# A change to a kernel

A Trainium2 kernel in raw Bass. Each change is traced through the code before it is run; then its result is given, and at the end why.

## The inputs

The reference program's inputs, by name, type and shape:

~~~text
L0_attn_q: float32 [1, 2048, 128]
L0_attn_W_query: float32 [16, 128, 8]
L0_attn_W_key: float32 [16, 128, 8]
L0_attn_W_val: float32 [16, 128, 8]
L0_attn_W_out: float32 [16, 8, 128]
L0_ffn_slot_init: float32 [64, 128]
L0_ffn_slot_scale: float32 [64, 1]
L0_ffn_w1: float32 [64, 256]
L0_ffn_b1: float32 [64]
L0_ffn_w2: float32 [64, 64]
L0_ffn_b2: float32 [64]
L0_ffn_gru_wih: float32 [384, 128]
L0_ffn_gru_whh: float32 [384, 128]
L0_ffn_gru_bih: float32 [384]
L0_ffn_gru_bhh: float32 [384]
L0_ffn_wv: float32 [128, 128]
L0_ffn_bv: float32 [128]
L0_ffn_wo: float32 [128, 128]
L0_ffn_bo: float32 [128]
L0_ffn_tau: float32 [1]
L0_c: float32 [1, 128]
L0_wmod: float32 [128, 768]
L1_attn_Wq: float32 [128, 128]
L1_attn_Wk: float32 [128, 128]
L1_attn_Wv: float32 [128, 128]
L1_attn_Wb: float32 [128]
L1_attn_ln_g: float32 [128]
L1_attn_ln_b: float32 [128]
L1_ffn_gate_w: float32 [64, 128]
L1_ffn_gate_b: float32 [64]
L1_ffn_expert_w: float32 [64, 128, 128]
L1_ffn_expert_b: float32 [64, 128]
L1_c: float32 [1, 128]
L1_wmod: float32 [128, 768]
L2_attn_Wr: float32 [128, 128]
L2_attn_Wk: float32 [128, 128]
L2_attn_Wv: float32 [128, 128]
L2_attn_Wo: float32 [128, 128]
L2_attn_W1: float32 [512, 128]
L2_attn_b1: float32 [512]
L2_attn_W2: float32 [128, 512]
L2_attn_b2: float32 [128]
L2_attn_ln1_g: float32 [128]
L2_attn_ln1_b: float32 [128]
L2_attn_ln2_g: float32 [128]
L2_attn_ln2_b: float32 [128]
L2_ffn_CB: float32 [128, 128]
L2_ffn_SCB: float32 [128]
L2_ffn_bias: float32 [128]
L2_c: float32 [1, 128]
L2_wmod: float32 [128, 768]
L3_attn_wq: float32 [128, 128]
L3_attn_wk: float32 [128, 128]
L3_attn_wv: float32 [128, 128]
L3_attn_wgq: float32 [128, 64]
L3_attn_wgk: float32 [128, 64]
L3_attn_wgv: float32 [128, 64]
L3_attn_r_out_w: float32 [64, 128]
L3_attn_gate_local_w: float32 [16, 8]
L3_attn_gate_remote_w: float32 [16, 8]
L3_attn_w_out: float32 [128, 128]
L3_ffn_centroids: float32 [8, 128]
L3_ffn_ln_g: float32 [128]
L3_ffn_ln_b: float32 [128]
L3_ffn_w1: float32 [8, 128, 512]
L3_ffn_b1: float32 [8, 512]
L3_ffn_w2: float32 [8, 512, 128]
L3_ffn_b2: float32 [8, 128]
L3_c: float32 [1, 128]
L3_wmod: float32 [128, 768]
~~~

## The kernel

This version passes the check below. Parts that the changes do not touch are left out, as marked.

~~~python
from contextlib import ExitStack
from itertools import accumulate
import numpy as np
import concourse.bass as bass
from concourse import mybir
F32 = mybir.dt.float32
BF16 = mybir.dt.bfloat16
I32 = mybir.dt.int32
U32 = mybir.dt.uint32
ALU = mybir.AluOpType
ACT = mybir.ActivationFunctionType
AX_X = mybir.AxisListType.X
P = 128
S = 2048
NT = S // P
BANK = 512
NC4 = S // BANK
LN_EPS = 1e-5
SHIFT_A, SCALE_A, GATE_A, SHIFT_B, SCALE_B, GATE_B = range(6)
class Chain:
    def __init__(self, eng, sem):
        self.eng, self.sem, self.n = eng, sem, 0
    def mark(self, ins):
        self.n += 1
        return ins.then_inc(self.sem, 1)
    def wait(self):
        self.eng.wait_ge(self.sem, self.n)
# ... lines 28 to 38 left out
    def sb(self, name, shape, dt=F32):
        return self.ctx.enter_context(self.nc.sbuf_tensor(f"{self.name}_{name}", shape, dt))
    def ps(self, name, shape, dt=F32):
        return self.ctx.enter_context(self.nc.psum_tensor(f"{self.name}_{name}", shape, dt))
    def sem(self, name):
        return self.nc.alloc_semaphore(f"{self.name}_{name}")
# ... lines 45 to 48 left out
        self.done, self.all = st.sem(f"{stage}_loaded"), 16 * len(names)
# ... lines 50 to 56 left out
def bcast(ap, *shape):
    return ap.broadcast_to(list(shape))
def c4(j):
    return slice(j * BANK, (j + 1) * BANK)
def c1(t):
    return slice(t * P, (t + 1) * P)
# ... lines 63 to 65 left out
        mm = pe.matmul(ps_cols[:, n:n + 1], wmod[:, c1(j)], g.silu[:, layer:layer + 1], start=True, stop=True)
    mm.then_inc(done, 1)
    for half in range(2):
        pe.matmul(ps_rows[:, half, 0:384], g.silu_rep[:, layer, :], wmod[:, 384 * half:384 * half + 384], start=True,
                  stop=True).then_inc(done, 1)
def mod_copies(act, g, layer, ps_cols, ps_rows, done):
    act.wait_ge(done, 1)
    at = 6 * layer
    for n, which, one in ((0, SHIFT_A, 0.0), (2, SCALE_A, 1.0)):
        act.activation(g.mod_cols[:, at + which:at + which + 4:3], ps_cols[:, n:n + 2], ACT.Identity, bias=one)
    for half in range(2):
# ... lines 77 to 83 left out
def stage_setup(nc, d, g):
    with Stage(nc, "setup") as st:
# ... lines 86 to 99 left out
        def load_x(eng, j):
            eng.dma_start(g.x[:, 4 * j:4 * j + 4, :],
                          d["x"][c4(j), :].rearrange("(t p) f -> p t f", p=P)).then_inc(x_loaded[j], 16)
        with st.block() as block:
# ... lines 104 to 111 left out
            def _(act):
                for j in (0, 2):
                    load_x(act, j)
                act.dma_start(g.ident[:], d["ident"]).then_inc(ident_loaded, 16)
# ... lines 116 to 146 left out
        link = Chain(pool, self.step)
# ... lines 148 to 155 left out
def spread_of_tokens(dve, link, g, mv, var, std, rstd, corr, var_ready, std_ready):
    for t in range(NT):
        link.mark(dve.bn_aggr(mv[:, t, :], g.stats[:, t, :]))
    link.wait()
# ... lines 160 to 166 left out
def stage_norm_affine(nc, g, name, src, out, gain, add_of, next_mod=None):
# ... lines 168 to 209 left out
def stage_norm(nc, g, name, src, normed, turned=None, scale_col=None, shift_col=None, beside=None, next_mod=None,
               gating=None):
# ... lines 212 to 269 left out
    for _ in range(products):
        pe.matmul(bank[:, 0:P], g.ident[:], g.ident[:], start=True, stop=True)
class Norm:
    def __init__(self, st, g, src, normed, scale_col, shift_col):
        self.g, self.src, self.normed, self.scale_col, self.shift_col = g, src, normed, scale_col, shift_col
# ... lines 275 to 288 left out
    def normalise(self, dve, tiles):
        for t in tiles:
            dve.tensor_scalar(self.normed[:, t, :], self.src[:, t, :], self.mv[:, t, 0:1], self.rstd[:, t:t + 1],
                              ALU.subtract, ALU.mult).then_inc(self.tile_normed, 1)
# ... lines 293 to 325 left out
L0_H, L0_K = 16, 8
GROUP = 4
SPLITS_Q = (0, 0, 1, 0, 1, 2)
SPLITS_K = (0, 1, 0, 2, 1, 0)
HEAD_BUFS = 3
HALF_ROWS = 64
TERMS = 6 * L0_K
WITH_MAX = TERMS + 3
MASK_BIG = -1e30
LOWEST = float(np.finfo(np.float32).min)
def splits_of(link, eng, parts, rest, full, done):
    link(eng.tensor_copy(parts[0], full))
    rest_parts(link, eng, parts, rest, full, done)
def rest_parts(link, eng, parts, rest, full, done):
    link(eng.tensor_tensor(rest, full, parts[0], ALU.subtract))
    link(eng.tensor_copy(parts[1], rest))
    eng.tensor_tensor(parts[2], rest, parts[1], ALU.subtract).then_inc(done, 1)
def stage_project_parts(nc, loads, w_name, g, layer, name, V_aug, qp, kp, q=None, drams=(), stored=None, beside=None,
                        rows_of_part=None):
    CHUNKS = 2 * NC4
    with Stage(nc, name) as st:
# ... lines 347 to 361 left out
        def term(n, i):
            return (kp, qp)[n // NC4][i][:, c4(n % NC4)]
        with st.block() as block:
# ... lines 365 to 386 left out
            def _(pe):
                pe.wait_ge(loads.done, loads.all)
                norm.turn(pe, 0, ps[:, NC4, :])
                for s in range(CHUNKS + 4):
                    if s + 1 < NC4:
                        norm.turn(pe, s + 1, ps[:, NC4 + s + 1, :])
                    if s < CHUNKS:
# ... lines 394 to 397 left out
                        pe.matmul(ps[:, s, :], w[:, 1 - s // NC4, :], g.hT[:, c4(s % NC4)], start=True, stop=True,
                                  skip_group_check=True).then_inc(full_done, 1)
                    if 2 <= s < CHUNKS + 2:
                        n = s - 2
                        pe.wait_ge(high_read, n + 1)
                        pe.matmul(ps[:, n, :], minus[:], term(n, 0), start=False, stop=True,
                                  skip_group_check=True).then_inc(rest_done, 1)
                    if s >= 4:
                        n = s - 4
                        pe.wait_ge(middle_read, n + 1)
                        pe.matmul(ps[:, n, :], minus[:], term(n, 1), start=False, stop=True,
                                  skip_group_check=True).then_inc(last_done, 1)
# ... lines 410 to 416 left out
            def _(act):
                act.wait_ge(loads.done, loads.all)
                act.activation(w[:, 0, :], w[:, 0, :], ACT.Identity, scale=L0_K ** -0.5).then_inc(scaled, 1)
                norm.root(act)
                norm.scale(act, 0, ps[:, NC4, :])
                for s in range(CHUNKS + 4):
                    if s + 1 < NC4:
                        norm.scale(act, s + 1, ps[:, NC4 + s + 1, :])
                    if s < CHUNKS:
                        act.wait_ge(full_done, s + 1)
                        if q is not None and s >= NC4:
                            act.activation(q[:, c4(s - NC4)], ps[:, s, :], ACT.Identity)
                        act.activation(term(s, 0), ps[:, s, :], ACT.Identity).then_inc(high_read, 1)
                    n = s - 4
                    if n >= 0 and n % 2 == 1:
                        act.wait_ge(last_done, n + 1)
                        act.activation(term(n, 2), ps[:, n, :], ACT.Identity).then_inc(low_read[1], 1)
                    j = s - CHUNKS
                    if j >= 0:
                        act.wait_ge(v_done, j + 1)
                        act.activation(V_aug[:, 4 * j:4 * j + 4, :, 0:L0_K],
                                       ps[:, j, :].rearrange("p (t h k) -> p t h k", t=4, h=L0_H), ACT.Identity)
            @block.vector
            def _(dve):
                norm.start(dve)
                norm.normalise(dve, range(NT))
                for s in range(CHUNKS + 2):
                    if s < CHUNKS:
                        dve.wait_ge(rest_done, s + 1)
                        dve.tensor_copy(term(s, 1), ps[:, s, :]).then_inc(middle_read, 1)
                    n = s - 2
                    if n >= 0 and n % 2 == 0:
                        dve.wait_ge(last_done, n + 1)
                        dve.tensor_copy(term(n, 2), ps[:, n, :]).then_inc(low_read[0], 1)
            @block.gpsimd
            def _(pool):
                pool.wait_ge(norm.tile_normed, NT)
                pool.memset(V_aug[:, :, :, L0_K + 1:], 0.0).then_inc(v_filled, 1)
                pool.memset(V_aug[:, :, :, L0_K:L0_K + 1], 1.0).then_inc(v_filled, 1)
                if beside is not None:
                    beside(pool)
                rows_finish(pool, g)
                pool.wait_ge(v_filled, 2)
def load_piece(eng, Q, K, qp, kp, h, landed, half, r, which):
    operand, parts, part = ((Q, qp, SPLITS_Q[r]), (K, kp, SPLITS_K[r]))[which]
# ... lines 462 to 477 stand in the diff
        ps_s = ps_sv[:, 0:3, :]
        ps_v = ps_sv[:, 3, :]
        first_scores = [ps_m[:, 0, :], ps_m[:, 1, :], ps_sv[:, 0:2, :].rearrange("p b n -> p (b n)"),
                        ps_sv[:, 2:4, :].rearrange("p b n -> p (b n)")]
        loaded_high = st.sem("loaded_high")
# ... lines 483 to 490 stand in the diff
        m_read = st.sem("m_read")
        nm_ready = st.sem("nm_ready")
        nm_copied = st.sem("nm_copied")
        nm_placed = [st.sem("nm_placed0"), st.sem("nm_placed1")]
        first_filled = st.sem("first_filled")
        first_read = st.sem("first_read")
# ... lines 497 to 526 stand in the diff
        LOAD = 16 * len(pieces)
        with st.block() as block:
            @block.sync
            def _(sp):
                for piece in high:
                    load_piece(sp, Q, K, qp, kp, 0, loaded_high, *piece)
                for h in range(1, L0_H):
                    if h >= HEAD_BUFS:
                        for done in scored:
                            sp.wait_ge(done, (h - HEAD_BUFS + 1) * NT * NC4 // 2)
                    for piece in pieces:
                        load_piece(sp, Q, K, qp, kp, h, loaded[h % HEAD_BUFS], *piece)
# ... lines 539 to 555 stand in the diff
                    n = place[what]
                    if n >= 2:
# ... lines 558 to 565 stand in the diff
                            mm = pe.matmul(dst[:, i * BANK:(i + 1) * BANK], Q[at, h % HEAD_BUFS, c1(t)],
                                           K[at, h % HEAD_BUFS, c4(2 * half + i)], start=True, stop=True)
# ... lines 568 to 695 stand in the diff
                for i, what in enumerate(turns):
                    if i in negate_before:
# ... lines 698 to 717 stand in the diff
        OT = st.sb("OT", [P, S])
        ps_t = st.ps("ps_t", [P, 4, BANK])
        ps_o = st.ps("ps_o", [P, 4, BANK])
        w_gated = st.sem("w_gated")
        turned = st.sem("turned")
        copied = st.sem("copied")
        summed = st.sem("summed")
        chain = st.sem("chain")
        with st.block() as block:
            @block.tensor
            def _(pe):
                for t in range(NT):
                    mm = pe.transpose(ps_t[:, t // 4, c1(t % 4)], O[:, t, :], g.ident[:])
                    if t % 4 == 3:
                        mm.then_inc(turned, 1)
                pe.wait_ge(w_gated, 1)
                for t in range(NT):
                    if t % 4 == 0:
                        pe.wait_ge(copied, t // 4 + 1)
                    mm = pe.matmul(ps_o[:, t // 4, c1(t % 4)], OT[:, c1(t)], w[:], start=True, stop=True)
# ... lines 738 to 740 left out
            def _(act):
                for j in range(NC4):
                    act.wait_ge(turned, j + 1)
                    act.activation(OT[:, c4(j)], ps_t[:, j, :], ACT.Identity).then_inc(copied, 1)
            @block.vector
            def _(dve):
                dve.wait_ge(loads.done, loads.all)
# ... lines 748 to 754 left out
def layer0_attention(nc, d, g):
    with Stage(nc, "l0") as st:
        for_parts = Loads(nc, d, st, "parts", "l0_wqkv", "minus16")
        for_attend = Loads(nc, d, st, "attend", "ident16")
        for_out = Loads(nc, d, st, "out", "l0_wout")
        Q = st.sb("Q", [P, HEAD_BUFS, S], BF16)
        K = st.sb("K", [P, HEAD_BUFS, S], BF16)
        ones_placed = st.sem("ones_placed")
        loaded_first = st.sem("loaded_first")
        for half in range(2):
            at = HALF_ROWS * half + TERMS
            nc.sync.dma_start(K[at:at + 3], d["ones_l0"]).then_inc(ones_placed, 16)
        O = st.sb("O", [P, NT, P])
        V_aug = st.sb("V_aug", [P, NT, L0_H, 32])
        qp = [st.sb(f"qp{i}", [P, S], BF16) for i in range(3)]
        kp = [st.sb(f"kp{i}", [P, S], BF16) for i in range(3)]
        def first_rows(sp, which, part):
            for r in range(6):
                if (SPLITS_Q, SPLITS_K)[which][r] == part:
                    load_piece(sp, Q, K, qp, kp, 0, loaded_first, 0, r, which)
        stage_project_parts(nc, for_parts, "l0_wqkv", g, 0, "l0proj", V_aug, qp, kp, rows_of_part=first_rows)
        stage_l0_attend(nc, for_attend, g, V_aug, qp, kp, Q, K, ones_placed, loaded_first, O)
        stage_project_out(nc, for_out, "l0_wout", g, "l0out", O, mod_row(g, 0, GATE_A))
SLOTS, TOPK, HID = 64, 8, 64
def stage_l0_route(nc, loads, g, alpha, alphaT, w):
    with Stage(nc, "l0route") as st:
# ... lines 781 to 797 left out
        ps_m = st.ps("ps_m", [P, BANK])
# ... lines 799 to 812 left out
        with st.block() as block:
            @block.tensor
            def _(pe):
                pe.wait_ge(slots_ready, 1)
                pe.matmul(ps_m[:, 0:1], w.slots[:], mean_w[:], start=True, stop=True).then_inc(mean_done, 1)
                pe.wait_ge(mean_copied, 1)
                pe.matmul(ps_m[0:HID, 1:2], w1T[:, 1, :], mean_slot[:], start=True, stop=True).then_inc(bias_done, 1)
                norm.turn(pe, 0, ps_l[:, 0, :])
                for j in range(NC4):
# ... lines 822 to 826 left out
                    pe.matmul(ps_h[:, j, :], w1T[:, 0, :], g.hT[:, c4(j)], start=True,
# ... lines 828 to 841 left out
            def _(act):
                act.wait_ge(mean_done, 1)
                act.activation(mean_slot[:], ps_m[:, 0:1], ACT.Identity).then_inc(mean_copied, 1)
                act.wait_ge(bias_done, 1)
                act.activation(bias1[:], ps_m[0:HID, 1:2], ACT.Identity, bias=b1[:]).then_inc(bias_ready, 1)
# ... lines 847 to 867 left out
            def _(dve):
# ... lines 869 to 871 left out
                dve.wait_ge(loads.done, loads.all)
                dve.tensor_scalar(w.slots[:], w.slots[:], w.slot_scale[:], None, ALU.mult).then_inc(slots_ready, 1)
# ... lines 874 to 883 left out
                link.wait()
                for t in range(NT):
                    link.mark(dve.max(top[:, t, :], logits[:, t, :]))
                link.wait()
# ... lines 888 to 890 left out
                link.wait()
# ... lines 892 to 898 left out
def stage_l0_slots(nc, loads, g, alpha, alphaT, w):
    with Stage(nc, "l0slots") as st:
# ... lines 901 to 943 left out
        with st.block() as block:
            @block.sync
            def _(sp):
                sp.wait_ge(loads.done, loads.all)
                sp.dma_start(out_w[SLOTS:SLOTS + 1, :], loads["l0_bo"][:]).then_inc(bo_placed, 16)
            @block.tensor
            def _(pe):
# ... lines 951 to 953 left out
                for t in range(NT):
                    mm = pe.matmul(ps_i[:, P:P + 1], alpha[:, t, :], ones[:, 0:1], start=(t == 0), stop=(t == NT - 1),
                                   skip_group_check=True)
# ... lines 957 to 959 left out
                pe.transpose(ps_t[:, SLOTS:2 * SLOTS], gi[:], g.ident[0:SLOTS, 0:SLOTS]).then_inc(turned, 1)
                pe.wait_ge(turns_copied, 1)
                pe.wait_ge(loads.done, loads.all)
# ... lines 963 to 971 left out
                pe.matmul(ps_g[:, 384:512], one, b_hh[:, 256:384], start=False, stop=True,
                          skip_group_check=True).then_inc(gates_done, 1)
# ... lines 974 to 976 left out
                pe.transpose(ps_t[:, 0:SLOTS], n[:], g.ident[0:SLOTS, 0:SLOTS]).then_inc(turned, 1)
# ... lines 978 to 1037 left out
        w.slots = for_route["l0_slots"]
# ... lines 1039 to 1044 left out
def stage_l1_project(nc, loads, g, w):
    with Stage(nc, "l1proj") as st:
# ... lines 1047 to 1068 left out
        with st.block() as block:
            @block.tensor
            def _(pe):
                pe.wait_ge(loads.done, loads.all)
                tokens.turn(pe, 0, ps_q[:, 0, :])
                for j in range(NC4):
# ... lines 1075 to 1077 left out
                    pe.matmul(ps_q[:, j, :], wq[:], g.hT[:, c4(j)], start=True, stop=True).then_inc(q_done, 1)
# ... lines 1079 to 1138 left out
def stage_l1_chunks(nc, loads, g, w):
    with Stage(nc, "l1chunk") as st:
# ... lines 1141 to 1173 left out
        with st.block() as block:
# ... lines 1175 to 1295 left out
            def _(dve):
                link = Chain(dve, chain)
                for j in range(NC4):
                    dve.wait_ge(g_done, j + 1)
                    src = (ps_y if j < 2 else ps_t)[:, j % 2, :].rearrange("p (t f) -> p t f", t=4)
# ... lines 1301 to 1322 left out
def stage_l1_states(nc, loads, g, w, O):
    with Stage(nc, "l1state") as st:
        state = st.sb("state", [P, 2, P])
        V = st.sb("V", [P, 2, P])
        ps_v = st.ps("ps_v", [P, 2, BANK])
        ps_s = st.ps("ps_s", [P, BANK])
# ... lines 1329 to 1337 left out
        with st.block() as block:
            @block.tensor
            def _(pe):
                keep_busy(pe, g, ps_idle, 3)
                for c in range(NT):
# ... lines 1343 to 1354 left out
                    if c < NT - 1:
                        pe.matmul(ps_s[:, 0:P], w.k[:, c, :], V[:, c % 2, :], start=(c == 0), stop=True,
                                  skip_group_check=True).then_inc(s_done, 1)
# ... lines 1358 to 1394 left out
def layer1_delta(nc, d, g):
    with Stage(nc, "l1") as st:
# ... lines 1397 to 1401 left out
        O = st.sb("O", [P, NT, P])
# ... lines 1403 to 1411 left out
EXPERTS = 64
GANG = 64
# ... lines 1414 to 1417 left out
        self.loads, self.idx = loads, idx
# ... lines 1419 to 1431 left out
        link = Chain(dve, self.step)
# ... lines 1433 to 1443 left out
def stage_l1_route(nc, loads, g, idx, slot, member, gang_expert):
    with Stage(nc, "l1route") as st:
# ... lines 1446 to 1452 left out
        place = st.sb("place", [P, EXPERTS, NT])
# ... lines 1454 to 1518 left out
def stage_l1_experts(nc, d, g, loads, W, sorted_in, sorted_out, zeroed, weights_loaded, slot, member, gang_expert):
# ... lines 1520 to 1522 left out
    with Stage(nc, "l1exp") as st:
        ident16 = loads["ident16"]
# ... lines 1525 to 1548 left out
        with st.block() as block:
            @block.sync
            def _(sp):
                sp.wait_ge(scattered, 16 * NT)
                n = pairs // LOADS
                for i in range(LOADS):
                    src = sorted_in[i * n * P:(i + 1) * n * P, :]
                    sp.dma_start(rows[:, i * n:(i + 1) * n, :], src.rearrange("(k p) f -> p k f", p=P))\
                      .then_inc(rows_loaded[i], 16)
                for i in range(STORES):
                    sp.wait_ge(y_gated, QUADS // STORES * (i + 1))
                    m = GANGS // STORES
                    dst = sorted_out[i * m * GANG:(i + 1) * m * GANG, :]
# ... lines 1562 to 1650 left out
def layer1_experts(nc, d, g):
    sorted_in = nc.dram_tensor("l1_sorted_in", [GANGS * GANG, P], F32, kind="Internal").ap()
    sorted_out = nc.dram_tensor("l1_sorted_out", [GANGS * GANG, P], F32, kind="Internal").ap()
# ... lines 1654 to 1718 left out
    link = Chain(dve, m.step)
    link.mark(dve.memset(m.shifted[:], 0.0))
    link(dve.memset(m.count[:], 0.0))
    for _ in range(passes - 1):
# ... lines 1723 to 1729 left out
        link = Chain(dve, m.step)
# ... lines 1731 to 2021 left out
        loads = Loads(nc, d, st, "product", "l2_CBT", "l2_SCB", "l2_bias")
# ... lines 2023 to 2031 left out
        done = st.sem("done")
# ... lines 2033 to 2076 left out
WINDOW = 32
SPAN = P + WINDOW
L3_H, L3_K = 16, 8
LAT_H, LAT_K, LATENTS = 8, 8, 64
# ... lines 2081 to 2087 left out
        for operand, dram, part, at in ((Q, q_parts, SPLITS_Q[r], 0), (K, k_parts, SPLITS_K[r], WINDOW)):
# ... lines 2089 to 2101 left out
def stage_l3_latent(nc, loads, g, q, rem, gates, Q, K, q_parts, k_parts, stored, group_loaded):
    PROBS = 3
# ... lines 2104 to 2111 left out
        ident16 = loads["ident16"]
# ... lines 2113 to 2118 left out
        probs = st.sb("probs", [P, PROBS, LAT_H, LATENTS])
        neg_top = st.sb("neg_top", [P, 2, LAT_H])
        den = st.sb("den", [P, 2, LAT_H])
        rden = st.sb("rden", [P, 2, LAT_H])
# ... lines 2123 to 2136 left out
        scored = st.sem("scored")
        top_ready = st.sem("top_ready")
        sub_ready = st.sem("sub_ready")
        expd = st.sem("expd")
# ... lines 2141 to 2192 left out
                def values(t):
                    pe.wait_ge(pt_copied, t + 1)
                    if t < 2:
                        pe.wait_ge(r_copied, 1)
                        pe.wait_ge(gates_read, 1)
                    else:
                        pe.wait_ge(rem_copied, t - 1)
                    for c in range(4):
                        mm = pe.matmul(ps_r[:, t % 2, 0:P], PT[:, t % 2, c1(c)], R[:, c, :], start=(c == 0),
                                       stop=(c == 3))
                    mm.then_inc(rem_done, 1)
# ... lines 2204 to 2286 left out
def stage_l3_local(nc, d, loads, g, V_aug, Q, K, q_parts, k_parts, loaded, constants_placed, mask_placed, O):
    NG = L3_H // GROUP
    TURN_BUFS, SCORE_BUFS = 3, 3
    with Stage(nc, "l3loc") as st:
        ident16 = loads["ident16"]
        negmax = st.sb("negmax", [P, GROUP, NT])
        rest = st.sb("rest", [P, GROUP, NT])
        nm = st.sb("nm", [P, GROUP, 3, NT], BF16)
        nm_rows = st.sb("nm_rows", [3 * NT, GROUP, P], BF16)
        probs = st.sb("probs", [P, 3, GROUP, SPAN])
        pv_sb = st.sb("pv_sb", [P, 2, BANK])
        rden = st.sb("rden", [P, 4, GROUP])
        ps_m = st.ps("ps_m", [P, TURN_BUFS, BANK])
        ps_s = st.ps("ps_s", [P, SCORE_BUFS, BANK])
        ps_v = st.ps("ps_v", [P, 2, BANK])
        mask_copied = st.sem("mask_copied")
        m_done = st.sem("m_done")
        m_read = st.sem("m_read")
        nm_ready = st.sem("nm_ready")
        nm_placed = st.sem("nm_placed")
        scored = st.sem("scored")
        expd = st.sem("expd")
        pv_done = st.sem("pv_done")
        pv_copied = st.sem("pv_copied")
# ... lines 2311 to 2317 left out
        turns, place, plan, before = [], {}, {}, {}
# ... lines 2319 to 2365 left out
                def run(what):
                    i = place[what]
                    if i >= TURN_BUFS:
                        pe.wait_ge(m_read, i - TURN_BUFS + 1)
                    dst = ps_m[:, i % TURN_BUFS, :]
                    if what[0] == "max":
                        _, grp, t, half = what
                        if t == 0 and half == 0:
                            pe.wait_ge(loaded[grp % GROUP_BUFS], 16 * 12 * (grp // GROUP_BUFS + 1))
                            pe.wait_ge(constants_placed[grp % GROUP_BUFS], CONSTANT_ROWS)
                            if grp % GROUP_BUFS < 2:
                                pe.wait_ge(mask_placed[grp % GROUP_BUFS], 16 * 2)
                            else:
                                pe.wait_ge(mask_copied, 2)
                        for k in range(2):
                            h = 2 * half + k
                            mm = pe.matmul(dst[:, k * SPAN:(k + 1) * SPAN], Q[grp % GROUP_BUFS][0:L3_TERMS, h, c1(t)],
                                           K[grp % GROUP_BUFS][0:L3_TERMS, h, t * P:t * P + SPAN], start=True,
                                           stop=True)
                    elif what[0] == "nm":
                        pe.wait_ge(nm_ready, what[1] + 1)
                        for h in range(GROUP):
                            mm = pe.transpose(dst[0:3 * NT, h * 64:h * 64 + 64].bitcast(BF16),
                                              nm[:, h, :, :].rearrange("p s t -> p (s t)"), ident16[:])
                    else:
                        n = what[1]
                        pe.wait_ge(pv_copied, n + 1)
                        for k in range(4):
                            mm = pe.transpose(dst[:, c1(k)], pv_sb[:, n % 2, c1(k)], g.ident[:])
                    mm.then_inc(m_done, 1)
                def values(n):
                    grp, t = n // NT, n % NT
                    pe.wait_ge(expd, 2 * (n + 1))
                    if t % 4 == 0 and n >= 8:
                        pe.wait_ge(pv_copied, n // 4 - 1)
                    for h in range(GROUP):
                        out = ps_v[32 * h:32 * h + 32, n // 4 % 2, c1(t % 4)]
                        mm = pe.matmul(out, V_aug[:, t, GROUP * grp + h, :], probs[:, n % 3, h, 0:P], start=True,
                                       stop=(t == 0), skip_group_check=True)
                    if t >= 1:
                        for h in range(GROUP):
                            out = ps_v[32 * h:32 * h + 32, n // 4 % 2, c1(t % 4)]
                            mm = pe.matmul(out[:, 0:WINDOW], V_aug[:, t - 1, GROUP * grp + h, :],
                                           probs[:, (n - 1) % 3, h, P:SPAN], start=False, stop=True,
                                           skip_group_check=True)
                    mm.then_inc(pv_done, 1)
# ... lines 2412 to 2450 left out
                def negate(grp):
                    dve.wait_ge(m_read, place["max", grp, NT - 1, 1] + 1)
                    if grp >= 1:
                        dve.wait_ge(m_done, place["nm", grp - 1] + 1)
                    splits_of(link, dve, [nm[:, :, i, :] for i in range(3)], rest[:], negmax[:], nm_ready)
                def copy_values(n):
                    dve.wait_ge(pv_done, 4 * (n + 1))
                    if n >= 2:
                        dve.wait_ge(m_done, place["pv", n - 2] + 1)
                    dve.tensor_copy(pv_sb[:, n % 2, :], ps_v[:, n % 2, :]).then_inc(pv_copied, 1)
# ... lines 2461 to 2512 left out
        Q = [st.sb(f"Q{b}", [P, GROUP, S + WINDOW], BF16) for b in range(2)]
        K = [st.sb(f"K{b}", [P, GROUP, WINDOW + S], BF16) for b in range(2)]
# ... lines 2515 to 2518 left out
        V_aug = st.sb("V_aug", [P, NT, L3_H, 32])
# ... lines 2520 to 2533 left out
        O = g.hT[:].rearrange("p (t f) -> p t f", t=NT)
# ... lines 2535 to 2541 left out
CAP = S // E3
DIGIT, DIGITS = 4, 4
ROUNDS = 2 * DIGITS
CAND = 2 ** DIGIT - 1
# ... lines 2546 to 2548 left out
BY_VECTOR = LAST - 1
# ... lines 2550 to 2575 left out
        part = st.sb("part", [P, CAND], BF16)
# ... lines 2577 to 2596 left out
        ps_s, ps_y = ps_sy[:, CAP:CAP + E3 * NT], ps_sy[:, 0:CAP]
# ... lines 2598 to 2605 left out
        scored = st.sem("scored")
# ... lines 2607 to 3024 left out
        def sb(name, shape, dt=F32):
            return ctx.enter_context(nc.sbuf_tensor(name, shape, dt))
# ... lines 3027 to 3038 left out
        g.ident = sb("ident_sb", [P, P])
# ... lines 3040 to 3100 left out
    place, parity = np.arange(2 * WINDOW)[:, None] % WINDOW, np.arange(2 * WINDOW)[:, None] // WINDOW
    block = np.arange(BLOCKS)[:, None]
    in_block, after = query // WINDOW % 2 == parity, query // WINDOW - block
# ... lines 3104 to 3142 left out
~~~

## The check

Each version is built for the chip and then run in the instruction-level simulator with its race detector on. The run must end, and the outputs must be finite and agree with the reference within bounds. A version can fail by a data race, a semaphore race, a deadlock, NaN or inf, wrong values, a read of memory that it has not written, or a refusal by the build. The simulator fills memory that was never written with NaN and refuses most reads of bytes that still belong to an earlier tile. The race detector takes semaphore waits and drains, with what follows from them, as order. Queue order serves between TensorE's matmuls and transposes, except in the row-tile case below; on another engine it does not order a compute instruction's write after an earlier compute instruction's read, whatever the distance. It also counts as data races, when nothing orders them, two engines on one PSUM bank and 32-partition quadrant, reads included; two matmuls from different row tiles of one tiling mode into one bank and quadrant; and two Pool instructions in which different Q7 cores both read or both write the same 16 partitions, the cores being counted from each operand's start partition. A wait on an engine's compute instruction covers its earlier compute instructions. Most reads of SBUF or PSUM bytes last written under another tensor's name are refused, padding included.

## Change 1, to the kernel above

~~~diff
--- before.py
+++ after.py
@@ -462,16 +462,17 @@
     at = HALF_ROWS * half + r
     eng.dma_start(operand[at:at + TERMS - 5:6, h % HEAD_BUFS, :], parts[part][h:P:L0_H, :]).then_inc(landed, 16)
 def stage_l0_attend(nc, loads, g, V_aug, qp, kp, Q, K, ones_placed, loaded_first, O):
-    LEAD = 4
+    LEAD, HALF_NT, PASSES = 8, NT // 2, 2 * L0_H
     with Stage(nc, "l0att") as st:
         probs = st.sb("probs", [P, 2, NC4, BANK])
         half_negmax = st.sb("half_negmax", [P, 2, NT, 2])
-        negmax = st.sb("negmax", [P, NT])
-        rest = st.sb("rest", [P, NT])
-        nm = st.sb("nm", [P, 2, 3, NT], BF16)
-        nm_rows = st.sb("nm_rows", [3 * NT, 2, P], BF16)
+        negmax = st.sb("negmax", [P, HALF_NT])
+        rest = st.sb("rest", [P, HALF_NT])
+        nm = st.sb("nm", [P, 2, 3, HALF_NT], BF16)
+        nm_rows = st.sb("nm_rows", [3 * HALF_NT, 2, P], BF16)
         pv_sb = st.sb("pv_sb", [P, 2, BANK])
-        rden = st.sb("rden", [P, 4, NC4])
+        rden = st.sb("rden", [P, 2, 4, 2])
+        fold = st.sb("fold", [P, 2 * 32])
         ident16 = loads["ident16"]
         ps_m = st.ps("ps_m", [P, 2, 2 * BANK])
         ps_sv = st.ps("ps_sv", [P, 4, BANK])
@@ -483,8 +484,7 @@
         loaded = [st.sem(f"loaded{b}") for b in range(HEAD_BUFS)]
         scored = [st.sem("scored_low"), st.sem("scored_high")]
         expd = st.sem("expd")
-        last_scored = [st.sem("last_scored_low"), st.sem("last_scored_high")]
-        last_expd = st.sem("last_expd")
+        folded = st.sem("folded")
         pv_done = st.sem("pv_done")
         pv_copied = st.sem("pv_copied")
         m_filled = st.sem("m_filled")
@@ -497,30 +497,25 @@
         negmax_ready = st.sem("negmax_ready")
         pool_chain = st.sem("pool_chain")
         chain = st.sem("chain")
-        turns, place = [], {}
-        negate_before = {}
-        plan = {}
-        for s in range(-1, L0_H + 1):
-            slots = range(LEAD if s < 0 else NT if s < L0_H else 1)
-            for kt in slots:
-                tile = NT + kt if s < 0 else NT * (s + 1) + LEAD + kt
-                uses = []
-                if s >= L0_H - 1 and kt == 3 * (L0_H - s):
-                    uses.append(("pv", s - 1))
-                head, t = tile // NT, tile % NT
-                if t == 0 and 1 <= head <= L0_H:
-                    negate_before[len(turns) + len(uses)] = head - 1
-                if t == (1 if head == 1 else 2) and 1 <= head <= L0_H:
-                    uses.append(("nm", head - 1))
-                if head < L0_H:
-                    uses += [("max", head, t, half) for half in range(2)]
-                for what in uses:
-                    place[what] = len(turns)
-                    if what[0] == "nm" and what[1] >= 2:
-                        place["pv", what[1] - 2] = len(turns)
-                    turns.append(what)
-                plan[s, kt] = uses
-        last_pair = [ps_m[:, place["nm", L0_H - 1] % 2, :], ps_sv[:, 0:2, :].rearrange("p b n -> p (b n)")]
+        maxima = [(NT * h + t, half) for h in range(L0_H) for t in range(NT) for half in range(2)][2 * HALF_NT:]
+        turns, place, negate_before, plan = [], {}, {}, {}
+        for n in range(-LEAD, PASSES * NT):
+            uses = []
+            at = n + LEAD
+            if at % NT == 0 and at // NT < PASSES:
+                negate_before[len(turns)] = at // NT
+            if at % NT == 3 and at // NT < PASSES:
+                uses.append(("nm", at // NT))
+            if n % (2 * NT) == 12 and n > 2 * NT:
+                uses.append(("pv", n // (2 * NT) - 1))
+            if at < len(maxima):
+                uses.append(("max",) + maxima[at])
+            for what in uses:
+                place[what] = len(turns)
+                turns.append(what)
+            plan[n] = uses
+        place["pv", L0_H - 1] = len(turns)
+        turns.append(("pv", L0_H - 1))
         filled_by = list(accumulate(2 if what[0] == "max" else 1 for what in turns))
         pieces = [(half, r, which) for half in range(2) for r in range(6) for which in range(2)]
         high = pieces[len(pieces) // 2:]
@@ -539,17 +534,16 @@
             @block.gpsimd
             def _(pool):
                 link = Chain(pool, pool_chain)
-                for h in range(L0_H):
-                    pool.wait_ge(negmax_ready, h + 1)
-                    splits_of(link, pool, [nm[:, h % 2, i, :] for i in range(3)], rest[:], negmax[:], nm_ready)
-                    if h >= 2:
-                        pool.wait_ge(nm_copied, h - 1)
-                    else:
-                        pool.wait_ge(m_read, place["nm", h] + 1)
+                pool.tensor_tensor(fold[:], g.ident[:, 0:64], g.ident[:, 64:128], ALU.add).then_inc(folded, 1)
+                for n in range(PASSES):
+                    h, side = n // 2, n % 2
+                    pool.wait_ge(negmax_ready, n + 1)
+                    splits_of(link, pool, [nm[:, side, i, :] for i in range(3)], rest[:], negmax[:], nm_ready)
+                    pool.wait_ge(nm_copied, n + 1)
                     for half in range(2):
                         at = HALF_ROWS * half + TERMS
-                        pool.dma_start(Q[at:at + 3, h % HEAD_BUFS, :],
-                                       nm_rows[:, h % 2, :]).then_inc(nm_placed[h % 2], 16)
+                        pool.dma_start(Q[at:at + 3, h % HEAD_BUFS, S // 2 * side:S // 2 * (side + 1)],
+                                       nm_rows[:, side, :]).then_inc(nm_placed[side], 16)
             @block.tensor
             def _(pe):
                 def run(what):
@@ -558,8 +552,9 @@
                         pe.wait_ge(m_read, n - 1)
                     dst = ps_m[:, n % 2, :]
                     if what[0] == "max":
-                        _, h, t, half = what
-                        if t == 0 and half == 0:
+                        _, tile, half = what
+                        h, t = tile // NT, tile % NT
+                        if h >= 1 and t == 0 and half == 0:
                             pe.wait_ge(loaded[h % HEAD_BUFS], LOAD * ((h - 1) // HEAD_BUFS + 1))
                         for i in range(2):
                             at = slice(HALF_ROWS * i, HALF_ROWS * i + TERMS)
@@ -568,128 +563,109 @@
                             if i == 0:
                                 mm.then_inc(m_filled, 1)
                     elif what[0] == "nm":
+                        n = what[1]
+                        pe.wait_ge(nm_ready, n + 1)
+                        if n == 0:
+                            pe.wait_ge(loads.done, loads.all)
+                        mm = pe.transpose(dst[0:3 * HALF_NT, 0:P // 2].bitcast(BF16), nm[:, n % 2, :, :].rearrange(
+                            "p s t -> p (s t)"), ident16[:])
+                    else:
                         h = what[1]
-                        pe.wait_ge(nm_ready, h + 1)
-                        if h == 0:
-                            pe.wait_ge(loads.done, loads.all)
-                        mm = pe.transpose(dst[0:3 * NT, BANK:BANK + P // 2].bitcast(BF16), nm[:, h % 2, :, :].rearrange(
-                            "p s t -> p (s t)"), ident16[:])
-                        if h >= 2:
-                            mm = turn_values(h - 2, dst)
-                    else:
-                        mm = turn_values(what[1], dst)
+                        pe.wait_ge(folded, 1)
+                        pe.wait_ge(pv_copied, 2 * (h + 1))
+                        for side in range(2):
+                            for i in range(4):
+                                at = 256 * side + 64 * i
+                                mm = pe.matmul(dst[:, at:at + 64], pv_sb[:, side, c1(i)], fold[:], start=True,
+                                               stop=True)
                     mm.then_inc(m_filled, 1)
-                def turn_values(h, dst):
-                    pe.wait_ge(pv_copied, h + 1)
-                    for i in range(4):
-                        mm = pe.transpose(dst[:, c1(i)], pv_sb[:, h % 2, c1(i)], g.ident[:])
-                    return mm
-                def values(h, kt, part):
-                    if kt == 0 and h >= 1 and part == 0:
-                        pe.wait_ge(pv_copied, h)
+                def values(u, part):
+                    n, two = u // HALF_NT, u % HALF_NT
+                    if two == 0 and n >= 1 and part == 0:
+                        pe.wait_ge(pv_copied, n)
                     cols = slice(part * BANK // 2, (part + 1) * BANK // 2)
-                    for c in range(NC4):
-                        if part == 0 and h < L0_H - 1:
-                            pe.wait_ge(expd, (h * NT + kt) * NC4 + c + 1)
-                        elif part == 0 and c % 2 == 0:
-                            pe.wait_ge(last_expd, kt * 2 + c // 2 + 1)
-                        mm = pe.matmul(ps_v[32 * c:32 * c + 32, cols], V_aug[:, kt, h, :], probs[:, kt % 2, c, cols],
-                                       start=(kt == 0 and part == 0), stop=(kt == NT - 1 and part == 1),
-                                       skip_group_check=True)
+                    for c in range(4):
+                        if part == 0:
+                            pe.wait_ge(expd, 4 * u + c + 1)
+                        mm = pe.matmul(ps_v[32 * c:32 * c + 32, cols], V_aug[:, 2 * two + c // 2, n // 2, :],
+                                       probs[:, u % 2, c, cols], start=(two == 0 and part == 0),
+                                       stop=(two == HALF_NT - 1 and part == 1), skip_group_check=True)
                     if part == 1:
                         mm.then_inc(pv_done, 1)
                 pe.wait_ge(loaded_first, LOAD // 2)
-                for n in range(2 * NT):
+                for n in range(2 * HALF_NT):
                     t, half = n // 2, n % 2
                     if n >= 4:
                         pe.wait_ge(first_read, n - 3)
                     for i in range(2):
                         pe.matmul(first_scores[n % 4][:, i * BANK:(i + 1) * BANK], Q[0:TERMS, 0, c1(t)],
                                   K[0:TERMS, 0, c4(2 * half + i)], start=True, stop=True).then_inc(first_filled, 1)
-                pe.wait_ge(first_read, 2 * NT)
-                for kt in range(LEAD):
-                    for what in plan[-1, kt]:
+                pe.wait_ge(first_read, 2 * HALF_NT)
+                pe.wait_ge(loaded_high, LOAD // 2)
+                for n in range(-LEAD, 0):
+                    for what in plan[n]:
                         run(what)
                 pe.wait_ge(ones_placed, 2 * 16)
-                pe.wait_ge(loaded_high, LOAD // 2)
-                for h in range(L0_H):
-                    pe.wait_ge(nm_placed[h % 2], 2 * 16 * (h // 2 + 1))
-                    for kt in range(NT):
-                        todo = list(plan[h, kt])
-                        for pair in range(2):
-                            n = (h * NT + kt) * NC4 + 2 * pair
-                            last = h == L0_H - 1
-                            if last and kt >= 1:
-                                pe.wait_ge(last_expd, 2 * kt + pair - 1)
-                            elif last and pair == 0:
-                                pe.wait_ge(m_read, place["nm", h] + 1)
-                            elif last:
-                                pe.wait_ge(expd, (L0_H - 1) * NT * NC4)
-                            elif n >= 2:
-                                pe.wait_ge(expd, n - 1)
-                            for i in range(2):
-                                at = slice(HALF_ROWS * i, HALF_ROWS * i + WITH_MAX)
-                                dst = last_pair[pair][:, i * BANK:(i + 1) * BANK] if last else ps_s[:, (n + i) % 3, :]
-                                pe.matmul(dst, K[at, h % HEAD_BUFS, c1(kt)],
-                                          Q[at, h % HEAD_BUFS, c4(2 * pair + i)], start=True,
-                                          stop=True).then_inc(last_scored[i] if last else scored[i], 1)
-                            if last and pair == 0:
-                                continue
-                            while todo and (pair == 1 or len(todo) > len(plan[h, kt]) // 2):
-                                run(todo.pop(0))
-                            for part in range(2) if last else [pair]:
-                                if kt >= 1:
-                                    values(h, kt - 1, part)
-                                elif h >= 1:
-                                    values(h - 1, NT - 1, part)
+                for n in range(PASSES * NT):
+                    h, side, kt = n // (2 * NT), n // NT % 2, n % NT
+                    if kt == 0:
+                        pe.wait_ge(nm_placed[side], 2 * 16 * (h + 1))
+                    if n >= 1:
+                        pe.wait_ge(expd, 2 * n - 1)
+                    for i in range(2):
+                        at = slice(HALF_ROWS * i, HALF_ROWS * i + WITH_MAX)
+                        pe.matmul(ps_s[:, (2 * n + i) % 3, :], K[at, h % HEAD_BUFS, c1(kt)],
+                                  Q[at, h % HEAD_BUFS, c4(2 * side + i)], start=True, stop=True).then_inc(scored[i], 1)
+                    for what in plan[n]:
+                        run(what)
+                    if n >= 2:
+                        values(n // 2 - 1, n % 2)
                 for part in range(2):
-                    values(L0_H - 1, NT - 1, part)
+                    values(PASSES * HALF_NT - 1, part)
                 run(("pv", L0_H - 1))
             @block.scalar
             def _(act):
-                def copy_values(h):
-                    act.wait_ge(pv_done, NT * (h + 1))
-                    if h >= 2:
-                        act.wait_ge(m_filled, filled_by[place["pv", h - 2]])
-                    act.activation(pv_sb[:, h % 2, :], ps_v, ACT.Identity).then_inc(pv_copied, 1)
-                for n in range((L0_H - 1) * NT * NC4):
-                    kt, c = n // NC4 % NT, n % NC4
-                    if n >= NT * NC4 and kt == 1 and c == 0:
-                        copy_values(n // (NT * NC4) - 1)
+                def copy_values(n):
+                    act.wait_ge(pv_done, HALF_NT * (n + 1))
+                    if n >= 2:
+                        act.wait_ge(m_filled, filled_by[place["pv", n // 2 - 1]])
+                    act.activation(pv_sb[:, n % 2, :], ps_v, ACT.Identity).then_inc(pv_copied, 1)
+                for n in range(2 * PASSES * NT):
+                    u = n // 4
+                    if n % (2 * NT) == 6 and n > 2 * NT:
+                        copy_values(n // (2 * NT) - 1)
                     act.wait_ge(scored[n % 2], n // 2 + 1)
-                    if n // NC4 >= 2:
-                        act.wait_ge(pv_done, n // NC4 - 1)
-                    act.activation(probs[:, kt % 2, c, :], ps_s[:, n % 3, :], ACT.Exp).then_inc(expd, 1)
-                for n in range(2 * NT):
-                    kt, pair = n // 2, n % 2
-                    if n == 2:
-                        copy_values(L0_H - 2)
-                    for i in range(2):
-                        act.wait_ge(last_scored[i], n + 1)
-                    act.wait_ge(pv_done, (L0_H - 1) * NT + kt - 1)
-                    act.activation(probs[:, kt % 2, 2 * pair:2 * pair + 2, :].rearrange("p c n -> p (c n)"),
-                                   last_pair[pair], ACT.Exp).then_inc(last_expd, 1)
-                copy_values(L0_H - 1)
+                    if u >= 2:
+                        act.wait_ge(pv_done, u - 1)
+                    act.activation(probs[:, u % 2, n % 4, :], ps_s[:, n % 3, :], ACT.Exp).then_inc(expd, 1)
+                copy_values(PASSES - 1)
             @block.vector
             def _(dve):
                 link = Chain(dve, chain)
-                def negate(h):
-                    if h > 0:
-                        dve.wait_ge(m_read, place["max", h, NT - 1, 1] + 1)
-                        dve.wait_ge(nm_ready, h)
+                def negate(n):
+                    h, ts = n // 2, slice(HALF_NT * (n % 2), HALF_NT * (n % 2) + HALF_NT)
+                    if n > 0:
+                        dve.wait_ge(m_read, place["max", HALF_NT * (n + 1) - 1, 1] + 1)
+                        dve.wait_ge(nm_ready, n)
                     else:
-                        dve.wait_ge(first_read, 2 * NT)
-                    dve.tensor_tensor(negmax[:], half_negmax[:, h % 2, :, 0], half_negmax[:, h % 2, :, 1],
+                        dve.wait_ge(first_read, 2 * HALF_NT)
+                    dve.tensor_tensor(negmax[:], half_negmax[:, h % 2, ts, 0], half_negmax[:, h % 2, ts, 1],
                                       ALU.min).then_inc(negmax_ready, 1)
                 def normalise(h, src):
-                    v = src[:, 0:BANK].rearrange("p (i c k) -> p i c k", i=4, c=NC4)
+                    v = src[:, 0:BANK].rearrange("p (s i c k) -> p s i c k", s=2, i=4, c=2)
                     if h >= 1:
                         dve.wait_ge(m_read, place["pv", h - 1] + 1)
-                    link(dve.reciprocal(rden[:], v[:, :, :, L0_K]))
-                    o = O[:, :, L0_K * h:L0_K * (h + 1)].rearrange("p (c i) k -> p i c k", c=NC4)
-                    dve.tensor_tensor(o, v[:, :, :, 0:L0_K], bcast(rden[:].unsqueeze(3), P, 4, NC4, L0_K),
-                                      ALU.mult).then_inc(m_read, 1)
-                for n in range(2 * NT):
+                    for side in range(2):
+                        link.mark(dve.reciprocal(rden[:, side], v[:, side, :, :, L0_K]))
+                    link.wait()
+                    for side in range(2):
+                        o = O[:, HALF_NT * side:HALF_NT * (side + 1), L0_K * h:L0_K * (h + 1)].rearrange(
+                            "p (c i) k -> p i c k", c=2)
+                        out = dve.tensor_tensor(o, v[:, side, :, :, 0:L0_K], bcast(rden[:, side].unsqueeze(3), P, 4, 2,
+                                                                                   L0_K), ALU.mult)
+                        if side == 1:
+                            out.then_inc(m_read, 1)
+                for n in range(2 * HALF_NT):
                     dve.wait_ge(first_filled, 2 * (n + 1))
                     dve.tensor_reduce(half_negmax[:, 0, n // 2, n % 2:n % 2 + 1], first_scores[n % 4], AX_X, ALU.max,
                                       negate=True).then_inc(first_read, 1)
@@ -698,20 +674,19 @@
                         negate(negate_before[i])
                     dve.wait_ge(m_filled, filled_by[i])
                     src = ps_m[:, i % 2, :]
-                    h = what[1]
                     if what[0] == "max":
-                        t, half = what[2:]
+                        tile, half = what[1:]
+                        h, t = tile // NT, tile % NT
                         dve.tensor_reduce(half_negmax[:, h % 2, t, half:half + 1], src, AX_X, ALU.max,
                                           negate=True).then_inc(m_read, 1)
                     elif what[0] == "nm":
-                        if h >= 2:
-                            dve.wait_ge(nm_placed[h % 2], 2 * 16 * (h // 2))
-                        dve.tensor_copy(nm_rows[:, h % 2, :], src[0:3 * NT, BANK:BANK + P // 2].bitcast(BF16))\
-                           .then_inc(nm_copied if h >= 2 else m_read, 1)
-                        if h >= 2:
-                            normalise(h - 2, src)
+                        n = what[1]
+                        if n >= 2:
+                            dve.wait_ge(nm_placed[n % 2], 2 * 16 * (n // 2))
+                        dve.tensor_copy(nm_rows[:, n % 2, :], src[0:3 * HALF_NT, 0:P // 2].bitcast(BF16))\
+                           .then_inc(nm_copied, 1)
                     else:
-                        normalise(h, src)
+                        normalise(what[1], src)
 def stage_project_out(nc, loads, w_name, g, name, O, gate_row):
     with Stage(nc, name) as st:
         w = loads[w_name]
~~~

### Trace

1. Hunks in order.
 - Hunk 1: `LEAD` becomes 8, with HALF_NT = 8 and PASSES = 32. `negmax`, `rest`, `nm` and `nm_rows` halve along the tokens, `rden` is reshaped, and `fold` [P, 64] is new.
 - Hunk 2: `last_scored` and `last_expd` go; `folded` comes.
 - Hunk 3: the schedule lists `turns`, `place`, `negate_before` and `plan` are rebuilt for 32 passes of 16 key tiles.
 - Hunk 4: Pool writes `fold` once; its loop then runs per pass, always waits on `nm_copied`, and places half a row of Q.
 - Hunks 5 and 6: `run`, `values` and the PE main loop change. The `ps_m` halves, the `ps_s` banks and `ps_v` are used with new indices.
 - Hunk 6 also changes Scalar (`copy_values`, exponentials) and Vector (`negate`, `normalise`, first maxima).
 - Hunk 7: the Vector turn loop changes. The `nm` branch increments only `nm_copied`.

2. Space and operands. `fold` adds 256 bytes per partition. `negmax` and `rest` lose 32 each, `nm` loses 96, `nm_rows` is no wider, and `rden` stays at 16 floats. PSUM stays at `ps_m` 4 banks plus `ps_sv` 4 banks. The `fold` add on Pool reads only SBUF (`g.ident`), which is allowed, since GpSimd's bar is on PSUM. PE waits `folded` before reading it. The transpose writes [24, 128] bf16 into `dst[0:24, 0:64]`, with matching shapes.

3. The schedule lists. `maxima` drops its first 16 entries, which are tiles 0 to 7 of head 0; these come from the `first_scores` loop, `range(16)`. 496 entries remain. At n = -8, at = 0: `negate_before[0] = 0` and turn 0 is maxima[0].
 - at = 1 and 2 give turns 1 and 2.
 - at = 3 gives turn 3 = ("nm", 0) and turn 4 = maxima[3].
 - From there maxima[k] is turn k + 1, until at = 16, where len(turns) = 17, so `negate_before[17] = 1`. Turn 17 is maxima[16], turn 18 is maxima[17], turn 19 is maxima[18], turn 20 is ("nm", 1).
 - Pass 1 needs tiles 8 to 15, which are maxima[0] to maxima[15], turns 0 to 16 without turn 3. As an order of work this is right.

4. Head 0's high rows. Does a maximum of head 0 read Q and K rows 64 and up before they land? `pe.wait_ge(loaded_high, LOAD // 2)` now stands before the first `run`. LOAD is 384 and 12 pieces give 192. Closed. The two matmuls of a maximum, from different row tiles, go to two banks.

5. The score buffers. Step n writes banks 2n % 3 and (2n + 1) % 3; their previous users are scores 2n - 3 and 2n - 2. `pe.wait_ge(expd, 2 * n - 1)` covers exponentials 0 to 2n - 2, so both are read. For n = 1 it wants 1: score 3 goes to bank 0 after exponential 0, and score 2 takes bank 2, fresh after `first_read` 16. Closed.

6. Probabilities and values. Scalar's u = n // 4 covers two key tiles; slot c is tile 2·two + c // 2 and query chunk c % 2, matching `V_aug[:, 2 * two + c // 2, n // 2, :]`. Reuse of `probs[:, u % 2]` waits `pv_done` u - 1, that is, values(u - 2). The four `ps_v` outputs are on different quadrants, each opened once by `start` and covering separate columns in part 1. Closed.

7. Pool, pass 0. `splits_of` makes `nm_ready` 1. PE transposes in turn 3, Vector copies and raises `nm_copied` to 1, and Pool then issues its two DMAs on `nm_placed[0]`, 32 in all. PE waits 32 at n = 0. For pass 0 the chain is complete.

8. The count in `m_read`. PE's ring guard in `run` is `pe.wait_ge(m_read, n - 1)` with n the turn index, so it assumes one increment per turn. Who increments? In the Vector block, the "max" branch ends `.then_inc(m_read, 1)`, and `normalise` does so at side 1. The "nm" branch ends `.then_inc(nm_copied, 1)` and nothing else. Before the change it was `nm_copied if h >= 2 else m_read`, with `normalise(h - 2, src)` adding to `m_read` when h >= 2, so each turn gave one. `nm_copied` is its own `st.sem("nm_copied")`. The question is whether the missing count matters.

9. By hand. After turns 0, 1 and 2, `m_read` = 3. Turn 3 (nm 0) leaves 3. Turn 4 needs 3 and is granted; its reduce gives 4. Turn 5 needs 4, granted only after turn 4 is read; turn 6 needs 5. The ring merely loses its overlap. After turn 16 the value is 16 (17 turns less one).

10. Vector at i = 17. `if i in negate_before` calls `negate(1)` before turn 17. Its line is `dve.wait_ge(m_read, place["max", HALF_NT * (n + 1) - 1, 1] + 1)`. With n = 1 the key is ("max", 15, 1), which is maxima[15], placed at turn 16, so the wait is for 17. `m_read` stands at 16. Its only incrementer is Vector itself, whose next increment, in turn 17, lies behind this wait. Does another engine increment it? The printed Scalar, Pool and PE code never does. Vector waits for ever.

11. The rest follows. PE fills turn 17 (needs 16, granted), then turn 18 needs 17 and stops. Scalar finishes the scores it has and waits on `scored`; Pool waits `negmax_ready` 2. Even without `negate(1)`, turn 21, the first after ("nm", 1), would need 20, while turns 0 to 20 give at most 19.

12. Could something be met earlier? Up to turn 17:
 - `negate(0)` waits `first_read` 16 and reads tiles 0 to 7, while later reduces write tiles 8 to 15 of the same buffer.
 - `negmax` and `rest` are written once, and `nm_rows[:, 0]` once before its DMA waits on `nm_copied`.
 - PE's fill of turn 5 into `ps_m[:, 1]` waits on turn 4's read, which comes after turn 3's copy on Vector's queue and whose wait covers that earlier copy.
 - `pv_sb` is not reached.

 No race or unwritten read precedes the stop.

13. Weighing. The lost `m_read` increment in the `nm` branch is certain on every schedule and is met at `negate(1)`, before the later uses of `fold` or `normalise`. The forecast is a deadlock: Vector in `negate(1)` wanting 17 with 16 reachable, and PE stopped behind it.

Verdict before the run: it deadlocks (chance of passing: 2 in 100).

### Result

The version deadlocked.

~~~text
DeadlockException: Deadlock detected!
simulate(): machine quiescent with 44 timeline(s) still parked — deadlock:
  core 0 I-10900: parked on SemWait { wait: SyncWait { sync_type: semaphore, id: 145, ant_name: Some("l0att_m_read"), wait_mode: sem_ge_imm, wait_value: Some(17), wait_reg: None }, receive_overhead_ns: 11 }
  core 0 I-1354: parked on SemWait { wait: SyncWait { sync_type: semaphore, id: 145, ant_name: Some("l0att_m_read"), wait_mode: sem_ge_imm, wait_value: Some(17), wait_reg: None }, receive_overhead_ns: 29 }
  core 0 I-483: parked on SemWait { wait: SyncWait { sync_type: semaphore, id: 138, ant_name: Some("l0att_scored_low"), wait_mode: sem_ge_imm, wait_value: Some(32), wait_reg: None }, receive_overhead_ns: 0 }
[cut]
~~~

## Trying a fix

Steps 8 to 10 already name this fault: `l0att_m_read` parks at 17, the value `negate(1)` wants before turn 17, with 16 reachable. I-1354 and I-10900 both want 17; the cut message names neither engine. A repair must supply one `m_read` count for every `nm` turn.

~~~diff
--- before.py
+++ after.py
@@ -540,5 +540,5 @@
                     pool.wait_ge(negmax_ready, n + 1)
                     splits_of(link, pool, [nm[:, side, i, :] for i in range(3)], rest[:], negmax[:], nm_ready)
-                    pool.wait_ge(nm_copied, n + 1)
+                    pool.wait_ge(m_read, place["nm", n] + 1)
                     for half in range(2):
                         at = HALF_ROWS * half + TERMS
@@ -685,5 +685,5 @@
                             dve.wait_ge(nm_placed[n % 2], 2 * 16 * (n // 2))
                         dve.tensor_copy(nm_rows[:, n % 2, :], src[0:3 * HALF_NT, 0:P // 2].bitcast(BF16))\
-                           .then_inc(nm_copied, 1)
+                           .then_inc(m_read, 1)
                     else:
                         normalise(what[1], src)
~~~

Every turn now adds one to `m_read`, so turns 0 to 16 give 17 and `place[...] + 1` is exact for `negate`, `normalise` and the ring guard. Pool waits for the same copy by its turn number, as the old code did for the first two heads; `nm_copied` stays declared but unused. No space changes. The remaining risk is a fault hidden behind the stop, in `fold`, `rden` or `copy_values`; their counts and layouts recount correctly. Chance of passing: 88 in 100.

The patched version passed the check.

The run confirms that one `m_read` increment in each `nm` turn lets the whole check pass; the patched version was not run on a chip. The patch cures the fault: Pool waits for the same copy under another semaphore. It gives up no overlap and no part of the change. No other line needs mending; `nm_copied` stays as an unused declaration. The try's "must" is too strong: the waits on `m_read` could instead be lowered by the `nm` turns counted in them, with a wait on `nm_copied` added where PE refills a half of `ps_m` last used by an `nm` turn. The pass also bears out the recount of `fold`, `rden` and `copy_values` for this check only.

## Why change 1 failed

A wait whose value is a turn's index plus one holds only while each turn adds exactly one to the semaphore. The rule comes from the code.

In the earlier kernel `nm_copied if h >= 2 else m_read` gave that one for the first two heads. From head 2 on, `normalise(h - 2, src)` gave it in the same turn.

A chip would hang too (not run): the Trainium skill's page "Debugging Trainium Hangs" names unsatisfiable semaphore waits as a cause.

The trace in hindsight. Steps 8 to 10 decided it, and their counts hold. The second stop named in step 11, turn 21, has the same root, and the patched version removes it too.

Step 11 names Scalar, Pool and PE as stopped but not the Sync queue. That queue is the likely holder of the parked `l0att_scored_low` wait for 32: at h = 3 its value is (3 - 3 + 1) * 16 * 4 // 2 = 32. The failing run settles the doubt whether unseen code might raise `m_read`: it stayed short of 17.

To carry over. When work that carried a semaphore increment is moved out of a turn into its own turn, recount that semaphore per kind of turn against every wait that uses a turn index as its value.
